# A change to a kernel

A Trainium2 kernel in raw Bass. Each change is traced through the code before it is run; then its result is given, and at the end why.

## The inputs

From the reference program:

~~~python
kernel_name = 'mk_vit_tower_cls_d1_tok_img768_r4_f1ec3d'
~~~

The reference program's inputs, by name, type and shape:

~~~text
x: float32 [64, 3, 96, 96]
cls_tok: float32 [1, 1, 192]
L0_tok_W: float32 [192, 768]
L0_tok_b: float32 [192]
L0_attn_qkv_w: float32 [576, 192]
L0_attn_qkv_b: float32 [576]
L0_attn_ln_g: float32 [192]
L0_attn_ln_b: float32 [192]
L0_ffn_f_know: float32 [128, 192, 128]
L0_ffn_r_know: float32 [128, 128, 192]
L0_ffn_W_fk: float32 [192, 64]
L0_ffn_b_fk: float32 [64]
L0_ffn_W_rk: float32 [192, 64]
L0_ffn_b_rk: float32 [64]
L0_ffn_emb_fk: float32 [128, 64]
L0_ffn_emb_rk: float32 [128, 64]
~~~

## The kernel

This version passes the check below. Parts that the changes do not touch are left out, as marked.

~~~python
import numpy as np
import concourse.bass as bass
from concourse import mybir
from contextlib import ExitStack
F32 = mybir.dt.float32
BF16 = mybir.dt.bfloat16
I32 = mybir.dt.int32
U32 = mybir.dt.uint32
ALU = mybir.AluOpType
ACT = mybir.ActivationFunctionType
AX = mybir.AxisListType
BATCH, CH, IMG, PATCH = 64, 3, 96, 16
HP = IMG // PATCH
TOK = HP * HP + 1
D = 192
DH = D // 2
HEADS, HD = 12, 16
# ... lines 18 to 20 left out
LN_EPS = 1e-5
BETA = 0.2
SCALE = HD ** -0.5
G_IMG = 8
GROUPS = BATCH // G_IMG
TILES = G_IMG // 2
SPAN = 64 + TOK
PAD = TOK + 2
SUB = G_IMG // 2 * CH * HP
LINE = PATCH * IMG
VG = 3
VGROUPS = HEADS // VG
VW = HD + 1
EXPERTS, RANK, DS, TOPK = 128, 128, 64, 4
TOKENS = BATCH * TOK
ROWS = 128
TTILES = -(-TOKENS // ROWS)
PTOK = TTILES * ROWS
LAST = TOKENS - (TTILES - 1) * ROWS
PAIRS = TTILES // 2
EARLY = (GROUPS - 1) * G_IMG * TOK // ROWS
MAX_BLOCKS = (PTOK * TOPK + EXPERTS * (ROWS - 1)) // ROWS
SB = 4
RING = 3
BODY = SB * RING
STEPS = -(-MAX_BLOCKS // BODY)
BLOCKS = STEPS * BODY
SLOTS = BLOCKS * ROWS
def tower(nc, x, cls_tok, tok_w, tok_b, qkv_w, qkv_b, ln_g, ln_b,
          f_know, r_know, w_fk, b_fk, w_rk, b_rk, emb_fk, emb_rk, out):
    ctx = ExitStack()
    with ctx:
        phase = [ctx]
        def sb(name, shape, dt=F32):
            return phase[0].enter_context(nc.sbuf_tensor(name, shape, dt))
        def sem(name):
            return ctx.enter_context(nc.semaphore(name))
        bank = [ctx.enter_context(nc.psum_tensor(f"bank{i}", [128, 512], F32)) for i in range(8)]
        h2_dram = nc.dram_tensor("h2_dram", [PTOK, D], F32, kind="Internal").ap()
        wide_dram = nc.dram_tensor("wide_dram", [SLOTS, D], F32, kind="Internal").ap()
        mid_dram = nc.dram_tensor("mid_dram", [SLOTS, RANK], F32, kind="Internal").ap()
        ident = sb("ident", [128, 128])
        ones = sb("ones", [128, 128])
        before = sb("before", [128, 128], BF16)
        after = sb("after", [128, 128], BF16)
# ... lines 66 to 78 left out
        tok_nat = sb("tok_nat", [DH, 2, CH * PATCH * PATCH])
        tok_wT = sb("tok_wT", [128, CH * HALVES, D])
        tok_bias = sb("tok_bias", [SPAN, D])
        qkv_nat = sb("qkv_nat", [DH, 6, D])
        w_qkT = sb("w_qkT", [DH, 2, 2 * HEADS, 2, HD])
        w_vT = sb("w_vT", [DH, 2, D])
        g_col = sb("g_col", [DH, 2])
        b_col = sb("b_col", [DH, 2])
# ... lines 87 to 99 left out
        embT = sb("embT", [DS, 2, EXPERTS])
        wr_nat = sb("wr_nat", [DH, 2, 2, DS])
        wrT = sb("wrT", [DS, 2, D])
        br_col = sb("br_col", [DS, 2])
# ... lines 104 to 112 stand in the diff
        owner = sb("owner", [1, 2, BLOCKS], I32)
        step_has = sb("step_has", [1, 2, STEPS])
        steps_f = sb("steps_f", [1, 2])
        steps_used = sb("steps_used", [1, 2], I32)
# ... lines 117 to 121 left out
        slots = sb("slots", [ROWS, TTILES, 2 * TOPK], I32)
        phase[0] = ExitStack()
        lines = [sb(f"lines{s}", [SUB, LINE]) for s in range(2)]
        patches = [sb(f"patches{s}", [SUB, HALVES, HP, 128]) for s in range(2)]
        pixT = sb("pixT", [128, HALVES, CH, G_IMG, 64])
# ... lines 127 to 130 left out
        va = sb("va", [SPAN, TILES])
        rr = sb("rr", [SPAN, TILES])
        rt = sb("rt", [SPAN, TILES])
        xn = sb("xn", [SPAN, TILES, D])
        xnT = sb("xnT", [DH, 2, G_IMG, TOK])
        xnT_rep = sb("xnT_rep", [DH, 2 * G_IMG, VG, TOK])
        qk_pad = sb("qk_pad", [128, 2 * QUADS * G_IMG, PAD])
        qk_sum = sb("qk_sum", [128, 2 * QUADS * G_IMG, TOK])
        qk = sb("qk", [128, 2 * QUADS, G_IMG, TOK])
        k_quad = sb("k_quad", [128, QUADS * G_IMG, HEADS_PER_QUAD, TOK])
        vals = sb("vals", [VG * TOK, G_IMG, VGROUPS, VG, VW])
        smax = sb("smax", [SPAN, 2, HEADS])
        probs = sb("probs", [SPAN, 2, HEADS, TOK])
        probsT = sb("probsT", [VG * TOK, 2, VGROUPS, SPAN])
        rsum = sb("rsum", [SPAN, HEADS])
        att = sb("att", [SPAN, HEADS, HD])
# ... lines 147 to 154 stand in the diff
        top8 = [sb(f"top8_{i}", [ROWS, 2, 8]) for i in range(2)]
        idx8 = [sb(f"idx8_{i}", [ROWS, 2, 8], U32) for i in range(2)]
        nmax = [sb(f"nmax{i}", [ROWS, 2]) for i in range(2)]
        etop = [sb(f"etop{i}", [ROWS, 2, TOPK]) for i in range(2)]
# ... lines 159 to 163 left out
        rank = sb("rank", [ROWS, TTILES, 2 * EXPERTS])
# ... lines 165 to 167 left out
        cum = sb("cum", [128, 2])
        base_c = sb("base_c", [128, 2])
        diag = sb("diag", [128, 2, 128])
        base_b = sb("base_b", [128, 2 * EXPERTS])
        passed = sb("passed", [128, 2, BLOCKS], BF16)
        srank = [sb(f"srank{i}", [ROWS, 2 * EXPERTS]) for i in range(2)]
        pick = sb("pick", [ROWS, 2 * TOPK, EXPERTS])
        phase[0].close()
        phase[0] = ExitStack()
        xs = [sb(f"xs{r}", [ROWS, SB, D]) for r in range(RING)]
        fw = [sb(f"fw{r}", [128, SB, 256]) for r in range(RING)]
        xsT = [sb(f"xsT{i}", [128, 256]) for i in range(2)]
        os_ = [sb(f"os{r}", [ROWS, SB, D]) for r in range(RING)]
        gat = [sb(f"gat{i}", [ROWS, TOPK, D]) for i in range(2)]
        comb = [sb(f"comb{i}", [ROWS, D]) for i in range(2)]
        phase[0].close()
        phase[0] = ctx
# ... lines 185 to 190 left out
        consts = sem("consts")
# ... lines 192 to 200 left out
        patch_done = sem("patch_done")
        patches_ready = sem("patches_ready")
        rep_ready = sem("rep_ready")
        st_ready = sem("st_ready")
# ... lines 205 to 210 stand in the diff
        top_ready = sem("top_ready")
        wt_step = sem("wt_step")
        slot_step = sem("slot_step")
        comb_step = [sem(f"comb_step{p}") for p in range(2)]
# ... lines 215 to 229 left out
        pT_copied = sem("pT_copied")
        pv_done = sem("pv_done")
        o_read = sem("o_read")
        h2_ready = sem("h2_ready")
# ... lines 234 to 239 stand in the diff
        x2T_copied = sem("x2T_copied")
        logit_filled = sem("logit_filled")
        logit_ready = sem("logit_ready")
        nmax_ready = sem("nmax_ready")
# ... lines 244 to 251 left out
        scattered = [sem(f"scattered{i}") for i in range(2)]
        xs_loaded = [[sem(f"xs_loaded{p}_{r}") for r in range(RING)] for p in range(2)]
        fw_loaded = [[sem(f"fw_loaded{p}_{r}") for r in range(RING)] for p in range(2)]
        t_filled = [sem(f"t_filled{p}") for p in range(2)]
        t_copied = [sem(f"t_copied{p}") for p in range(2)]
        y_filled = [sem(f"y_filled{p}") for p in range(2)]
        y_copied = [sem(f"y_copied{p}") for p in range(2)]
        y_stored = [[sem(f"y_stored{p}_{i}") for i in range(RING)] for p in range(2)]
        idx_ready = [sem(f"idx_ready{p}") for p in range(2)]
        gathered = [[sem(f"gathered{p}_{i}") for i in range(2)] for p in range(2)]
        comb_ready = [sem(f"comb_ready{p}") for p in range(2)]
        comb_out = [[sem(f"comb_out{p}_{i}") for i in range(2)] for p in range(2)]
# ... lines 264 to 267 left out
        f_view = f_know.rearrange("n (p j) r -> (n p) (j r)", j=2)
        r_view = r_know.rearrange("n r d -> (n r) d")
        SUPERS = STEPS * RING
        W_LOADS = 16
        PAIRED = 2 * PAIRS
        @block.sync
        def _(sp):
            sp.sem_inc(stored, 1)
            for i in range(2):
                sp.sem_inc(comb_out[1][i], 1)
            sp.dma_start(lines[0][:], lines_view[0:SUB, :]).then_inc(lines_loaded[0], 16)
            sp.dma_start(lines[1][:], lines_view[SUB:2 * SUB, :]).then_inc(lines_loaded[1], 16)
            n = 0
            sp.dma_start(tok_nat[:], tok_w.rearrange("(c p) k -> p c k", p=DH)).then_inc(tok_loaded, 16)
            for dst, src in (
# ... lines 283 to 294 left out
                sp.dma_start(dst, src, allow_slow_non_contiguous=True).then_inc(w_loaded, 16)
                n += 1
            sp.wait_ge(w_loaded, 16 * n)
            for a in range(2):
                sp.dma_start(tok_bias[64 * a:64 * a + 1, :], cls_tok[0]).then_inc(cls_loaded, 16)
            sp.wait_ge(consts, 1)
            sp.dma_start(h2_dram[TOKENS:PTOK, :], zeros[0:PTOK - TOKENS, 0:D]).then_inc(zeroed, 16)
            def zero_slots(g):
                for dram, width in ((wide_dram, D), (mid_dram, RANK)):
                    k = SLOTS * width // 128 // ZW // GROUPS
                    view = dram.rearrange("(p r) d -> p (r d)", p=128).rearrange("p (k z) -> p k z", z=ZW)
                    sp.dma_start(view[:, bass.ds(g * k, k), :], zeros[:, None, :].to_broadcast([128, k, ZW]))\
                      .then_inc(zeroed, 16)
            def store_group(g):
                sp.wait_ge(h2_ready, TILES * (g + 1))
                for a in range(2):
                    rows = h2_dram[bass.ds(g * G_IMG * TOK, G_IMG * TOK), :]
                    view = rows.rearrange("(t a n) d -> n t a d", a=2, n=TOK)
                    sp.dma_start(view[:, :, a, :], h2[64 * a:64 * a + TOK]).then_inc(stored, 16)
            def load_lines(g1):
                for s in range(2):
                    sp.wait_ge(patches_ready, 2 * (g1 - 1) + s + 1)
                    row = g1 * (2 * SUB) + s * SUB
                    sp.dma_start(lines[s][:], lines_view[bass.ds(row, SUB), :]).then_inc(lines_loaded[s], 16)
            load_lines(1)
            with sp.Fori(0, GROUPS - 2) as g:
                load_lines(g + 2)
                zero_slots(g)
# ... lines 323 to 366 stand in the diff
            with sp.Fori(0, PAIRS) as p:
                for i in range(2):
                    store_out(2 * p + i, i, ROWS)
            store_out(PAIRED, 0, LAST)
            for i in range(2):
                sp.wait_ge(comb_out[1][i], 16 * (PAIRS + (1 - i)) + 1)
        @block.gpsimd
        def _(pool):
# ... lines 375 to 379 left out
            pool.memset(zeros[:], 0.0).then_inc(consts, 1)
            link(pool.memset(ident[:], 0.0))
            link(pool.affine_select(out=ident[:], in_=ident[:], compare_op=ALU.not_equal, fill=1.0,
                                    base=0, pattern=[[-1, 128]], channel_multiplier=1))
            link(pool.iota(part_i[:], pattern=[[0, 1]], base=0, channel_multiplier=1))
            pool.memset(ones[:], 1.0).then_inc(consts, 1)
            def head_masks():
# ... lines 387 to 389 left out
                pool.affine_select(out=head_mask[:], in_=head_mask[:], compare_op=ALU.is_ge, fill=0.0,
                                   base=TOK - 1, pattern=[[TOK, VG], [0, VW]], channel_multiplier=-1)\
                    .then_inc(consts, 1)
            def routing_constants():
# ... lines 394 to 407 left out
                pool.memset(zeros_bf[:], 0.0).then_inc(consts, 1)
            def regroup(g1, s):
                pool.wait_ge(lines_loaded[s], 16 * (g1 + 1))
                take(pool)
                if not (isinstance(g1, int) and g1 == 0):
                    pool.wait_ge(ring_filled, 10 * (g1 - 1) + 2 * s + 2)
                    take(pool)
                for half in range(HALVES):
                    w = LINE // HALVES
                    src = lines[s][:, half * w:(half + 1) * w].rearrange("q (r w c) -> q w r c", r=8, c=PATCH)
# ... lines 418 to 420 left out
            def group(g, more):
                pool.wait_ge(h_ready, 2 * (g + 1))
                pool.wait_ge(res_used, g + 1)
                pool.tensor_tensor(h_res[:], h[:], v_bias[:, None, :].to_broadcast([SPAN, TILES, D]),
                                   ALU.add).then_inc(res_ready, 1)
                n = QUADS * G_IMG
                for k in range(2):
# ... lines 428 to 431 left out
                    pool.tensor_tensor(qk_sum[:, q * n:(q + 1) * n, :], v[:, :, 0:TOK], v[:, :, 2:PAD],
                                       ALU.add).then_inc(sums_ready, 1)
# ... lines 434 to 446 left out
            pool.wait_ge(zeroed, 16 * (1 + 2 * GROUPS))
            def scatter_x2(t, i):
                pool.wait_ge(slot_ready, t + 1)
                take(pool)
                for e in range(TOPK):
                    pool.indirect_dma_start(wide_dram, bass.IndirectOffsetOnAxis(ap=slot_now[i][:, e:e + 1], axis=0),
                                            x2t[i][:], None).then_inc(scattered[i], 16)
# ... lines 454 to 457 left out
            def expert_rows(layer):
                width = (RANK, D)[layer]
                used = pool.value_load(steps_used[0:1, layer:layer + 1], min_val=1, max_val=STEPS)
                with pool.Fori(0, STEPS) as s, pool.If(s < used):
                    for r in range(RING):
                        pool.wait_ge(y_copied[layer], s * (BODY // 2) + 2 * r + 4)
                        rows = wide_dram[bass.ds((s * RING + r) * (SB * ROWS), SB * ROWS), 0:width]
                        pool.dma_start(rows.rearrange("(k p) d -> p k d", p=ROWS), os_[r][:, :, 0:width])\
                            .then_inc(y_stored[layer][r], 16)
                for r in range(RING):
                    pool.wait_ge(y_stored[layer][r], used * 16)
# ... lines 469 to 479 left out
            def scatter_mid(t, i, k):
                pool.wait_ge(comb_ready[0], t + 1)
                take(pool)
                for e in range(TOPK):
                    pool.indirect_dma_start(
                        mid_dram, bass.IndirectOffsetOnAxis(ap=slot_put[i][:, TOPK + e:TOPK + e + 1], axis=0),
                        comb[i][:, 0:RANK], None).then_inc(comb_out[0][i], 16)
# ... lines 487 to 498 left out
            for i in range(2):
                pool.wait_ge(gathered[1][i], 64 * (PAIRS + (1 - i)))
        @block.tensor
        def _(pe):
            pe.sem_inc(x2T_filled, 2)
            pe.sem_inc(p_transposed, 2)
            pe.sem_inc(hot_used, 2)
            for layer in range(2):
                pe.sem_inc(y_filled[layer], 2 * RING)
            fills = [0]
            fill_banks = [bank[(3, 4, 6, 7)[n % 4]] for n in range(15)] + [bank[7], bank[0], bank[1]]
            def filled(ins):
# ... lines 511 to 572 left out
            def to_pixels(g1, u0):
                for s in range(2):
                    pe.wait_ge(patches_ready, 2 * g1 + s + 1)
# ... lines 576 to 582 left out
            def embed(g1, j, first):
                f, t = divmod(j, 2)
                if j == 0:
                    pe.wait_ge(ring_emptied, 10 * g1 + 4 + 2)
                if t == 0 and not first:
                    pe.wait_ge(v_masked, 4 * g1 - 1 + f)
# ... lines 589 to 680 left out
            pe.wait_ge(consts, 2)
# ... lines 682 to 695 left out
            pe.wait_ge(consts, 4)
            pe.wait_ge(o_read, TILES * GROUPS + 1)
            pe.wait_ge(scores_read, TILES * GROUPS + 2)
            pe.matmul(bank[4][:, 0:256], zeros_bf[:, 0:128], zeros_bf[:], start=True, stop=False,
                      skip_group_check=True)
            def route_transpose(t, i):
                pe.wait_ge(x2t_ready, t + 1)
# ... lines 703 to 706 left out
                last.then_inc(x2T_filled, 1)
# ... lines 708 to 714 left out
            def route(t, i, then):
                pe.wait_ge(hot_ready, t + 1)
                for e in range(TOPK):
                    last = pe.matmul(bank[4][:, 0:256], before[:], hot[i][:, :, e, :], start=False, stop=False,
                                     skip_group_check=True)
                last.then_inc(rank_filled, 1)
                if then is not None:
                    route_transpose(then, i)
                pe.wait_ge(rank_copied, t + 1)
                for e in range(TOPK):
                    last = pe.matmul(bank[4][:, 0:256], after[:], hot[i][:, :, e, :], start=False, stop=False,
                                     skip_group_check=True)
                last.then_inc(hot_used, 1)
                if then is not None:
                    route_logits(then, i)
# ... lines 730 to 732 left out
            with pe.Fori(0, PAIRS - 1) as p:
                for i in range(2):
                    route(2 * p + i, i, 2 * p + 2 + i)
            route(PAIRED - 2, 0, PAIRED)
            route(PAIRED - 1, 1, None)
            route(PAIRED, 0, None)
            pe.wait_ge(plan_ev, 1)
            for r in range(2):
                last = pe.matmul(bank[5][:, r:r + 1], upto[:], nblk[:, r:r + 1], start=True, stop=True)
            last.then_inc(plan_ps, 1)
            pe.wait_ge(plan_ev, 2)
            for r in range(2):
                last = pe.matmul(bank[6][:, r * 128:(r + 1) * 128], ones[:], diag[:, r, :], start=True, stop=True)
            last.then_inc(plan_ps, 1)
            pe.wait_ge(plan_ev, 3)
            for r in range(2):
                last = pe.matmul(bank[7][0:1, r * BLOCKS:(r + 1) * BLOCKS], ones_bf[:], passed[:, r, :],
                                 start=True, stop=True)
            last.then_inc(plan_ps, 1)
            pe.wait_ge(plan_ev, 4)
            def experts(layer):
                parts = (2, 1)[layer]
                kp = (DH, RANK)[layer]
# ... lines 756 to 776 stand in the diff
                            pe.wait_ge(y_copied[layer], s * (BODY // 2) + n // 2 + 1)
                        pe.wait_ge(t_copied[layer], s * BODY + n + 3)
                        dst = bank[2 + (n // 2) % 2][:, (k % 2) * 256:(k % 2) * 256 + width]
                        for j in range(parts):
                            w = fw[r][0:kp, k, j * 128:(j + 1) * 128] if layer == 0 else fw[r][:, k, 0:D]
                            last = pe.matmul(dst, xsT[n % 2][0:kp, j * ROWS:(j + 1) * ROWS], w,
                                             start=j == 0, stop=j == parts - 1)
                        if k % 2 == 1:
                            last.then_inc(y_filled[layer], 1)
            experts(0)
            experts(1)
        @block.scalar
        def _(act):
# ... lines 790 to 793 left out
            for layer in range(2):
                act.sem_inc(t_copied[layer], 2)
            act.wait_ge(consts, 1)
            for a, n, w in ((pixT[:].rearrange("p a b c d -> p (a b c) d"), HALVES * CH * G_IMG, 64),
                            (qk_pad[:], 2 * QUADS * G_IMG, PAD),
                            (k_quad[:].rearrange("p a b c -> p (a b) c"), QUADS * G_IMG * HEADS_PER_QUAD, TOK)):
# ... lines 800 to 802 left out
            def pixels(g1, u0):
                for u in range(4):
                    s, half = divmod(u, 2)
                    act.wait_ge(ring_filled, u0 + u + 1)
                    if u == 0 and not (isinstance(g1, int) and g1 == 0):
                        act.wait_ge(patch_done, 2 * g1)
                    src = bank[u % 2][:, 0:HP * SUB].rearrange("p (k b n) -> p k b n", k=CH, b=4)
                    dst = pixT[:, half, :, s * 4:(s + 1) * 4, 1:TOK]
                    act.activation(dst, src, ACT.Copy).then_inc(ring_emptied, 1)
            def projections(g):
                for f in range(2):
                    act.wait_ge(xn_transposed, 2 * g + f + 1)
                    src = bank[2 + 3 * f][0:DH, :].rearrange("p (k a n) -> p k a n", k=2, a=4)[:, :, :, 0:TOK]
                    act.activation(xnT[:, :, 4 * f:4 * f + 4, :], src, ACT.Copy).then_inc(xnT_copied, 1)
                act.wait_ge(xnT_copied, 2 * (g + 1))
                act.activation(xnT_rep[:], xnT[:].rearrange("p k (i o) n -> p (k i) o n", o=1)
                               .to_broadcast([DH, 2 * G_IMG, VG, TOK]), ACT.Copy).then_inc(rep_ready, 1)
# ... lines 820 to 829 left out
            def quads(g):
                act.wait_ge(cat_ready, 2 * g + 3)
                for hh in range(HEADS_PER_QUAD):
                    rows = slice(32 * hh, 32 * hh + 32)
# ... lines 834 to 844 left out
            def attention(g, more):
                projections(g)
                quads(g)
                if more:
# ... lines 849 to 859 left out
            with act.Fori(0, GROUPS - 1) as g:
                attention(g, True)
            attention(GROUPS - 1, False)
            def route_T(t, i):
                act.wait_ge(x2T_filled, t + 3)
                act.activation(x2T[i][:].rearrange("p j n -> p (j n)"), bank[i][0:DH, 0:2 * ROWS], ACT.Copy)\
                   .then_inc(x2T_copied, 1)
            def route_exp(t, i):
                act.wait_ge(nmax_ready, t + 1)
                for r in range(2):
                    act.activation(escr[i][:, r, :], logit[i][:, r, :], ACT.Exp, bias=nmax[i][:, r:r + 1],
                                   accum_out=zsum[i][:, r:r + 1])
                    last = act.activation(etop[i][:, r, :], top8[i][:, r, 0:TOPK], ACT.Exp,
                                          bias=nmax[i][:, r:r + 1])
                last.then_inc(exp_done, 1)
            def route_rank(t, i):
# ... lines 876 to 895 stand in the diff
                used = act.value_load(steps_used[0:1, layer:layer + 1], min_val=1, max_val=STEPS)
                with act.Fori(0, STEPS) as s, act.If(s < used):
                    for n in range(BODY):
                        act.wait_ge(t_filled[layer], s * BODY + n + 1)
                        act.activation(xsT[n % 2][0:kp, 0:cols], bank[n % 2][0:kp, 0:cols], ACT.Copy)\
                           .then_inc(t_copied[layer], 1)
            act.wait_ge(plan_ev, 4)
            experts(0)
            experts(1)
        @block.vector
        def _(dve):
# ... lines 907 to 911 left out
            dve.sem_inc(cat_ready, 2)
            dve.sem_inc(scores_read, 2)
            dve.sem_inc(o_read, 1)
            dve.sem_inc(res_used, 1)
# ... lines 916 to 932 stand in the diff
            link(dve.tensor_scalar(tmp_col[:], neigh[:], 0.0, SCALE * (1 + BETA), ALU.is_equal, ALU.mult))
            link(dve.scalar_tensor_tensor(qk_scale[:, 0:1], neigh[:], -SCALE * BETA, tmp_col[:], ALU.mult, ALU.add))
            link(dve.memset(qk_scale[:, 1:2], 1.0))
            fills = [0]
            fill_banks = [bank[(3, 4, 6, 7)[n % 4]] for n in range(15)] + [bank[7], bank[0], bank[1]]
# ... lines 938 to 944 left out
            for c in range(6):
                b = got()
                for j in range(2):
                    if c < 4:
                        src = b[0:DH, j * DH:(j + 1) * DH].rearrange("p (n o k) -> p n o k", o=1, k=HD)
                        last = dve.tensor_copy(w_qkT[:, j, c * 6:(c + 1) * 6], src.to_broadcast([DH, 6, 2, HD]))
                    else:
                        last = dve.tensor_copy(w_vT[:, j, (c - 4) * DH:(c - 3) * DH], b[0:DH, j * DH:(j + 1) * DH])
# ... lines 953 to 956 left out
            link(dve.tensor_tensor(emb_sq[:], emb[:], emb[:], ALU.mult))
            link(dve.tensor_reduce(emb_n2[:], emb_sq[:], axis=AX.X, op=ALU.add))
            link(dve.tensor_scalar(emb_a[:], emb_n2[:], 1e-30, None, ALU.max))
            inverse_root(emb_y[:], emb_a[:], emb_t[:], emb_y_step, 0)
            link(dve.tensor_tensor(emb_n1[:], emb_n2[:], emb_y[:], ALU.mult))
            link(dve.tensor_scalar(emb_n1[:], emb_n1[:], 1e-8, None, ALU.add))
# ... lines 963 to 972 left out
            for j in range(2):
                dve.tensor_scalar(w_qkT[:, j].rearrange("p a b c -> p (a b c)"),
                                  w_qkT[:, j].rearrange("p a b c -> p (a b c)"), g_col[:, j:j + 1], None, ALU.mult)
                dve.tensor_scalar(w_vT[:, j, :], w_vT[:, j, :], g_col[:, j:j + 1], None, ALU.mult)
            dve.wait_ge(consts, 3)
            for m in range(G_IMG):
# ... lines 979 to 981 left out
            for b, v in ((bank[3], 1.0), (bank[4], 0.0), (bank[6], 0.0)):
# ... lines 983 to 986 left out
            def embedded(g1, f):
                dve.wait_ge(patch_done, 2 * g1 + f + 1)
                if f == 0 and not (isinstance(g1, int) and g1 == 0):
                    dve.wait_ge(res_ready, g1)
                dve.tensor_tensor(h[:, 2 * f:2 * f + 2, :],
                                  bank[2 + 3 * f][0:SPAN, 0:2 * D].rearrange("p (t d) -> p t d", t=2),
                                  tok_bias[:, None, :].to_broadcast([SPAN, 2, D]), ALU.add).then_inc(h_ready, 1)
                dve.wait_ge(h_ready, 2 * g1 + f + 1)
                take(dve)
                for j in range(2 * f, 2 * f + 2):
                    last = dve.bn_stats(st[:, j, :], h[:, j, :])
                if f == 1:
                    last.then_inc(st_ready, 1)
            def variance(g1):
                dve.wait_ge(st_ready, 3 * g1 + 1)
                take(dve)
                for j in range(TILES):
                    last = dve.bn_aggr(mv[:, j, :], st[:, j, :])
# ... lines 1005 to 1013 stand in the diff
                    dve.tensor_scalar(xn[:, j, :], h[:, j, :], mv[:, j, 0:1], rr[:, j:j + 1],
                                      ALU.subtract, ALU.mult).then_inc(xn_ready, 1)
            def values(g, f):
                mask = head_mask[:, None, :, 0:HD].to_broadcast([VG * TOK, 2 * VGROUPS, VG, HD])
                dve.wait_ge(v_filled, 4 * g + f + 1)
                src = bank[2 + 3 * (f % 2)][0:VG * TOK, 0:2 * D]
                dve.tensor_tensor(vals[:, 2 * f:2 * f + 2].rearrange("p m a b c -> p (m a) b c")[:, :, :, 0:HD],
                                  src.rearrange("p (a b c) -> p a b c", b=VG, c=HD), mask, ALU.mult)\
                   .then_inc(v_masked, 1)
            def cat(g, k):
                n = QUADS * G_IMG
                q = 1 - k
                dve.wait_ge(sums_ready, 2 * g + k + 1)
                dve.scalar_tensor_tensor(
                    qk[:, q * QUADS:(q + 1) * QUADS].rearrange("p a b c -> p (a b) c"),
                    qk_sum[:, q * n:(q + 1) * n, :], neigh[:, 0:1], qk_pad[:, q * n:(q + 1) * n, 1:1 + TOK],
                    ALU.mult, ALU.add).then_inc(cat_ready, 1)
            def softmax_in(g, j):
                b = bank[4 + 2 * (j % 2)]
# ... lines 1033 to 1039 left out
            def finish(g, j):
                dve.wait_ge(pv_done, TILES * g + j + 1)
                o = bank[3][0:SPAN, 256:256 + HEADS * VW].rearrange("p (a b) -> p a b", b=VW)
                dve.reciprocal(rsum[:], o[:, :, HD]).then_inc(fin_step, 1)
                dve.wait_ge(fin_step, TILES * g + j + 1)
                dve.tensor_tensor(att[:], o[:, :, 0:HD], rsum[:, :, None].to_broadcast([SPAN, HEADS, HD]),
                                  ALU.mult).then_inc(o_read, 1)
# ... lines 1047 to 1049 left out
                    dve.wait_ge(stored, 32 * g + 1)
                dve.tensor_tensor(h2[:, j, :], att[:].rearrange("p a b -> p (a b)"), h_res[:, j, :], ALU.add)\
                   .then_inc(h2_ready, 1)
                if j == TILES - 1:
# ... lines 1054 to 1070 stand in the diff
                if more:
                    embedded(g + 1, 1)
                softmax_in(g, 3)
# ... lines 1074 to 1089 stand in the diff
            b = got()
            dve.tensor_copy(r_bias[:], b[:, 0:256]).then_inc(setup_ev, 1)
# ... lines 1092 to 1117 stand in the diff
                dve.tensor_tensor(logit[i][:].rearrange("p r n -> p (r n)"), bank[2 + i][:, 0:256], r_bias[:],
                                  ALU.add).then_inc(logit_ready, 1)
                if weigh:
                    weight_sum(t - 1, 1 - i)
# ... lines 1122 to 1129 left out
                dve.tensor_scalar(nmax[i][:], top8[i][:, :, 0], -1.0, None, ALU.mult).then_inc(nmax_ready, 1)
# ... lines 1131 to 1136 left out
                dve.tensor_copy(idxf[:, bass.ds(t, 1)].rearrange("p t r k -> p (t r) k"), idx8[i][:, :, 0:TOPK])\
# ... lines 1138 to 1142 left out
                dve.tensor_tensor(
                    hot[i][:].rearrange("p r k n -> p (r k) n"),
                    iota_n[:, None, :].to_broadcast([ROWS, 2 * TOPK, EXPERTS]),
                    idxf[:, bass.ds(t, 1)].rearrange("p t r k -> p (t r k)")[:, :, None].to_broadcast([ROWS, 2 * TOPK, EXPERTS]),
                    ALU.is_equal).then_inc(hot_ready, 1)
            def weight_sum(t, i):
                dve.wait_ge(exp_done, t + 3)
                dve.tensor_reduce(s4[i][:], etop[i][:], axis=AX.X, op=ALU.add).then_inc(wt_step, 1)
            def weight_den(t, i):
                dve.wait_ge(wt_step, 4 * t + 1)
                dve.scalar_tensor_tensor(den[i][:], zsum[i][:], 1e-8, s4[i][:], ALU.mult, ALU.add).then_inc(wt_step, 1)
            def weight_inv(t, i):
                dve.wait_ge(wt_step, 4 * t + 2)
                dve.reciprocal(iden[i][:], den[i][:]).then_inc(wt_step, 1)
            def weight(t, i):
# ... lines 1158 to 1171 stand in the diff
                part(PAIRED, 0)
            dve.wait_ge(hot_used, TTILES + 2)
            cnt = bank[4][:, 0:256].rearrange("p (r n) -> p r n", r=2)
            link(dve.tensor_tensor(diag[:], cnt, ident[:, None, :].to_broadcast([128, 2, 128]), ALU.mult))
            link(dve.tensor_reduce(cum[:], diag[:], axis=AX.X, op=ALU.add))
            link(dve.tensor_scalar(cnt_i[:], cum[:], float(ROWS - 1), None, ALU.add))
# ... lines 1178 to 1181 left out
            link(dve.tensor_copy(cum[:], bank[5][:, 0:2]))
            link(dve.tensor_tensor(base_c[:], cum[:], nblk[:], ALU.subtract))
            link(dve.tensor_scalar(base_c[:], base_c[:], float(ROWS), None, ALU.mult))
            for r in range(2):
                last = dve.tensor_scalar(diag[:, r, :], ident[:], base_c[:, r:r + 1], None, ALU.mult)
# ... lines 1187 to 1191 left out
            link(dve.tensor_copy(base_b[:], bank[6][:, 0:256]))
            dve.wait_ge(plan_ps, 3)
            link(dve.tensor_scalar(owner[:].rearrange("p r b -> p (r b)"), bank[7][0:1, 0:2 * BLOCKS],
                                   float(EXPERTS - 1), None, ALU.min))
            link(dve.tensor_scalar(step_has[:], bank[7][0:1, 0:2 * BLOCKS].rearrange("p (r s n) -> p r s n", r=2, n=BODY)[:, :, :, 0],
                                   float(EXPERTS), None, ALU.is_lt))
            link(dve.tensor_reduce(steps_f[:], step_has[:], axis=AX.X, op=ALU.add))
            dve.tensor_copy(steps_used[:], steps_f[:]).then_inc(plan_ev, 1)
            def slot(t, i, k):
                dve.tensor_tensor(srank[i][:], rank[:, bass.ds(t, 1), :].rearrange("p a b -> p (a b)"), base_b[:],
                                  ALU.add).then_inc(slot_step, 1)
# ... lines 1203 to 1212 left out
                dve.tensor_copy(slots[:, bass.ds(t, 1), :].rearrange("p a b -> p (a b)"), slotf[i][:]).then_inc(slot_step, 1)
                if not (isinstance(k, int) and k == 0):
                    dve.wait_ge(scattered[i], 64 * k)
# ... lines 1216 to 1223 left out
            def combine(layer, t, i, k):
                width = (RANK, D)[layer]
                dve.wait_ge(gathered[layer][i], 64 * k)
                w = wts[:, bass.ds(t, 1)].rearrange("p t r k -> p (t r k)")
                for e in range(TOPK):
# ... lines 1229 to 1232 left out
                    else:
                        prev = h2r[:, bass.ds(t, 1), :].rearrange("p t d -> p (t d)") if e == 0 else acc[i][:, (e - 1) % 2, 0:width]
                        dst = comb[i][:, 0:width] if e == TOPK - 1 else acc[i][:, e % 2, 0:width]
                        if e == TOPK - 1:
                            if layer == 1:
                                dve.wait_ge(comb_out[1][i], 16 * (k - 1) + 1)
                            elif not (isinstance(k, int) and k == 1):
                                dve.wait_ge(comb_out[0][i], 64 * (k - 1))
                            if layer == 0:
                                dve.tensor_copy(slot_put[i][:], slots[:, bass.ds(t, 1), :].rearrange("p a b -> p (a b)"))
                        ins = dve.scalar_tensor_tensor(dst, g, we, prev, ALU.mult, ALU.add)
# ... lines 1244 to 1246 left out
                    else:
                        ins.then_inc(comb_ready[layer], 1)
# ... lines 1249 to 1265 left out
            def experts(layer):
                width = (RANK, D)[layer]
                used = dve.value_load(steps_used[0:1, layer:layer + 1], min_val=1, max_val=STEPS)
                def step(s):
                    for q in range(BODY // 2):
                        r = q // 2
                        dve.wait_ge(y_filled[layer], s * (BODY // 2) + q + 1 + 2 * RING)
                        if q % 2 == 0 and not isinstance(s, int):
                            dve.wait_ge(y_stored[layer][r], 16 * s)
                        src = bank[2 + q % 2][:].rearrange("p (k w) -> p k w", k=2)[:, :, 0:width]
# ... lines 1276 to 1300 left out
~~~

## The check

Each version is built for the chip and then run in the instruction-level simulator with its race detector on. The run must end, and the outputs must be finite and agree with the reference within bounds. A version can fail by a data race, a semaphore race, a deadlock, NaN or inf, wrong values, a read of memory that it has not written, or a refusal by the build. The simulator fills memory that was never written with NaN and refuses most reads of bytes that still belong to an earlier tile.

## Change 1, to the kernel above

~~~diff
--- before.py
+++ after.py
@@ -104,9 +104,12 @@
         r_mat = sb("r_mat", [DH, 2, 2 * EXPERTS])
         r_bias = sb("r_bias", [128, 2 * EXPERTS])
         h2r = sb("h2r", [ROWS, TTILES, D])
-        st2 = sb("st2", [ROWS, TTILES, 6])
         mv2 = sb("mv2", [ROWS, TTILES, 2])
         rs2 = sb("rs2", [ROWS, TTILES])
+        st2 = sb("st2", [ROWS, TTILES, 6])
+        va2 = sb("va2", [ROWS, TTILES])
+        rt2 = sb("rt2", [ROWS, TTILES])
+        nb2 = sb("nb2", [ROWS, TTILES])
         x2t = [sb(f"x2t{i}", [ROWS, D]) for i in range(2)]
         idxf = sb("idxf", [ROWS, TTILES, 2, TOPK])
         wts = sb("wts", [ROWS, TTILES, 2, TOPK])
@@ -147,8 +150,6 @@
         h2 = sb("h2", [SPAN, TILES, D])
         phase[0].close()
         phase[0] = ExitStack()
-        va2 = sb("va2", [ROWS, TTILES])
-        rt2 = sb("rt2", [ROWS, TTILES])
         x2T = [sb(f"x2T{i}", [DH, 2, ROWS]) for i in range(2)]
         logit = [sb(f"logit{i}", [ROWS, 2, EXPERTS]) for i in range(2)]
         escr = [sb(f"escr{i}", [ROWS, 2, EXPERTS]) for i in range(2)]
@@ -205,6 +206,7 @@
         rr_step = sem("rr_step")
         emb_y_step = sem("emb_y_step")
         rs2_step = sem("rs2_step")
+        nb2_ready = sem("nb2_ready")
         taken = sem("taken")
         smax_ready = sem("smax_ready")
         fin_step = sem("fin_step")
@@ -234,6 +236,7 @@
         stored = sem("stored")
         h2r_loaded = sem("h2r_loaded")
         st2_ready = sem("st2_ready")
+        va2_step = sem("va2_step")
         x2t_ready = sem("x2t_ready")
         idx_done = sem("idx_done")
         x2T_filled = sem("x2T_filled")
@@ -323,44 +326,55 @@
                 store_group(g)
             zero_slots(GROUPS - 2)
             store_group(GROUPS - 2)
-            zero_slots(GROUPS - 1)
             h2_tiles = h2_dram.rearrange("(t p) d -> p t d", p=ROWS)
             sp.wait_ge(stored, 32 * (GROUPS - 1) + 1)
             sp.dma_start(h2r[:, 0:EARLY, :], h2_tiles[:, 0:EARLY, :]).then_inc(h2r_loaded, 16)
+            zero_slots(GROUPS - 1)
             store_group(GROUPS - 1)
             sp.wait_ge(h2r_loaded, 16)
             sp.wait_ge(stored, 32 * GROUPS + 1)
             sp.wait_ge(zeroed, 16 * (1 + 2 * GROUPS))
             sp.dma_start(h2r[:, EARLY:, :], h2_tiles[:, EARLY:, :]).then_inc(h2r_loaded, 16)
-            def expert_loads(layer):
+            def expert_loads(layer, filled):
                 src = (wide_dram, mid_dram)[layer]
                 width = (D, RANK)[layer]
                 used = sp.value_load(steps_used[0:1, layer:layer + 1], min_val=1, max_val=STEPS)
-                with sp.Fori(0, STEPS) as s, sp.If(s < used):
+                def owners(s):
                     _, experts = nc.values_load_multi_w_load_instructions(
                         owner[0:1, layer, bass.ds(s * BODY, BODY)], engines=[mybir.EngineType.SP],
                         min_val=0, max_val=EXPERTS - 1,
                         skip_runtime_bounds_check_because="owner is clamped to the experts where it is computed")
+                    return experts
+                def load_rows(s, r):
+                    rows = src[bass.ds((s * RING + r) * (SB * ROWS), SB * ROWS), :]
+                    sp.dma_start(xs[r][:, :, 0:width], rows.rearrange("(k p) d -> p k d", p=ROWS))\
+                      .then_inc(xs_loaded[layer][r], 16)
+                def load_weights(experts, r):
+                    for k in range(SB):
+                        e = experts[r * SB + k]
+                        if layer == 0:
+                            sp.dma_start(fw[r][0:DH, k, :], f_view[bass.ds(e * DH, DH), :])\
+                              .then_inc(fw_loaded[0][r], 16)
+                        else:
+                            sp.dma_start(fw[r][:, k, 0:D], r_view[bass.ds(e * RANK, RANK), :])\
+                              .then_inc(fw_loaded[1][r], 16)
+                experts = owners(0)
+                for r in range(RING):
+                    load_weights(experts, r)
+                for i in range(2):
+                    sp.wait_ge(filled[i], 64 * (PAIRS + (1 - i)))
+                for r in range(RING):
+                    load_rows(0, r)
+                with sp.Fori(0, STEPS - 1) as s, sp.If(s + 1 < used):
+                    experts = owners(s + 1)
                     for r in range(RING):
-                        sp.wait_ge(y_filled[layer], 2 * (s * RING + r) + 2)
-                        rows = src[bass.ds((s * RING + r) * (SB * ROWS), SB * ROWS), :]
-                        sp.dma_start(xs[r][:, :, 0:width], rows.rearrange("(k p) d -> p k d", p=ROWS))\
-                          .then_inc(xs_loaded[layer][r], 16)
-                        for k in range(SB):
-                            e = experts[r * SB + k]
-                            if layer == 0:
-                                sp.dma_start(fw[r][0:DH, k, :], f_view[bass.ds(e * DH, DH), :])\
-                                  .then_inc(fw_loaded[0][r], 16)
-                            else:
-                                sp.dma_start(fw[r][:, k, 0:D], r_view[bass.ds(e * RANK, RANK), :])\
-                                  .then_inc(fw_loaded[1][r], 16)
+                        sp.wait_ge(y_filled[layer], 2 * (s * RING + r) + 2 + 2 * RING)
+                        load_rows(s + 1, r)
+                        load_weights(experts, r)
             sp.wait_ge(plan_ev, 4)
-            for i in range(2):
-                sp.wait_ge(scattered[i], 64 * (PAIRS + (1 - i)))
-            expert_loads(0)
-            for i in range(2):
-                sp.wait_ge(comb_out[0][i], 64 * (PAIRS + (1 - i)))
-            expert_loads(1)
+            expert_loads(0, scattered)
+            sp.wait_ge(comb_ready[0], 1)
+            expert_loads(1, comb_out[0])
             def store_out(t, i, n):
                 sp.wait_ge(comb_ready[1], t + 1)
                 sp.dma_start(out[bass.ds(t * ROWS, n), :], comb[i][0:n, :]).then_inc(comb_out[1][i], 16)
@@ -756,21 +770,24 @@
                 width = (RANK, D)[layer]
                 filled_ = t_filled[layer]
                 used = pe.value_load(steps_used[0:1, layer:layer + 1], min_val=1, max_val=STEPS)
+                def transposed(s, n):
+                    r, k = divmod(n, SB)
+                    if k == 0:
+                        pe.wait_ge(xs_loaded[layer][r], 16 * (s + 1))
+                    pe.wait_ge(t_copied[layer], s * BODY + n + 1)
+                    for j in range(parts):
+                        src = xs[r][:, k, j:D:2] if layer == 0 else xs[r][:, k, 0:RANK]
+                        last = pe.transpose(bank[n % 2][0:kp, j * ROWS:(j + 1) * ROWS], src, ident[:])
+                    last.then_inc(filled_, 1)
+                transposed(0, 0)
                 with pe.Fori(0, STEPS) as s, pe.If(s < used):
-                    def transposed(n):
-                        r, k = divmod(n, SB)
-                        if k == 0:
-                            pe.wait_ge(xs_loaded[layer][r], 16 * (s + 1))
-                        pe.wait_ge(t_copied[layer], s * BODY + n + 1)
-                        for j in range(parts):
-                            src = xs[r][:, k, j:D:2] if layer == 0 else xs[r][:, k, 0:RANK]
-                            last = pe.transpose(bank[n % 2][0:kp, j * ROWS:(j + 1) * ROWS], src, ident[:])
-                        last.then_inc(filled_, 1)
-                    transposed(0)
                     for n in range(BODY):
                         r, k = divmod(n, SB)
                         if n + 1 < BODY:
-                            transposed(n + 1)
+                            transposed(s, n + 1)
+                        else:
+                            with pe.If(s + 1 < used):
+                                transposed(s + 1, 0)
                         if k == 0:
                             pe.wait_ge(fw_loaded[layer][r], 16 * SB * (s + 1))
                         if k % 2 == 0:
@@ -876,20 +893,32 @@
                 act.wait_ge(rank_filled, t + 1)
                 act.activation(rank[:, bass.ds(t, 1), :].rearrange("p a b -> p (a b)"), bank[4][:, 0:256],
                                ACT.Copy).then_inc(rank_copied, 1)
+            def route_x2(t, i):
+                act.wait_ge(x2T_filled, t + 1)
+                act.activation(x2t[i][:], h2r[:, bass.ds(t, 1), :].rearrange("p t d -> p (t d)"), ACT.Identity,
+                               bias=nb2[:, bass.ds(t, 1)], scale=rs2[:, bass.ds(t, 1)]).then_inc(x2t_ready, 1)
+            def route(t, i, transposed, normalised):
+                route_exp(t, i)
+                route_rank(t, i)
+                if transposed is not None:
+                    route_T(transposed, i)
+                if normalised is not None:
+                    route_x2(normalised, i)
+            act.wait_ge(nb2_ready, 1)
+            for i in range(2):
+                route_x2(i, i)
             for i in range(2):
                 route_T(i, i)
-            with act.Fori(0, PAIRS - 1) as p:
+                route_x2(2 + i, i)
+            act.wait_ge(nb2_ready, 2)
+            with act.Fori(0, PAIRS - 2) as p:
                 for i in range(2):
-                    route_exp(2 * p + i, i)
-                    route_rank(2 * p + i, i)
-                    route_T(2 * p + 2 + i, i)
-            route_exp(PAIRED - 2, 0)
-            route_rank(PAIRED - 2, 0)
-            route_T(PAIRED, 0)
-            route_exp(PAIRED - 1, 1)
-            route_rank(PAIRED - 1, 1)
-            route_exp(PAIRED, 0)
-            route_rank(PAIRED, 0)
+                    route(2 * p + i, i, 2 * p + 2 + i, 2 * p + 4 + i)
+            route(PAIRED - 4, 0, PAIRED - 2, PAIRED)
+            route(PAIRED - 3, 1, PAIRED - 1, None)
+            route(PAIRED - 2, 0, PAIRED, None)
+            route(PAIRED - 1, 1, None, None)
+            route(PAIRED, 0, None, None)
             def experts(layer):
                 cols = (256, 128)[layer]
                 kp = (DH, RANK)[layer]
@@ -916,17 +945,22 @@
             dve.sem_inc(logit_ready, 2)
             for layer in range(2):
                 dve.sem_inc(y_copied[layer], 2)
-            def inverse_root(y, a, t, steps, n):
+            def root_guess(y, a, steps):
                 dve.tensor_scalar(y.bitcast(I32), a.bitcast(I32), -0.5, float(0x5f3759df), ALU.mult, ALU.add)\
                    .then_inc(steps, 1)
+            def root_newton(y, a, t, steps, n, i):
+                dve.wait_ge(steps, n + 3 * i + 1)
+                dve.tensor_tensor(t, y, y, ALU.mult).then_inc(steps, 1)
+                dve.wait_ge(steps, n + 3 * i + 2)
+                dve.scalar_tensor_tensor(t, t, -0.5, a, ALU.mult, ALU.mult).then_inc(steps, 1)
+                dve.wait_ge(steps, n + 3 * i + 3)
+                dve.scalar_tensor_tensor(y, t, 1.5, y, ALU.add, ALU.mult).then_inc(steps, 1)
+            ROOT = 10
+            def inverse_root(y, a, t, steps, n):
+                root_guess(y, a, steps)
                 for i in range(3):
-                    dve.wait_ge(steps, n + 3 * i + 1)
-                    dve.tensor_tensor(t, y, y, ALU.mult).then_inc(steps, 1)
-                    dve.wait_ge(steps, n + 3 * i + 2)
-                    dve.scalar_tensor_tensor(t, t, -0.5, a, ALU.mult, ALU.mult).then_inc(steps, 1)
-                    dve.wait_ge(steps, n + 3 * i + 3)
-                    dve.scalar_tensor_tensor(y, t, 1.5, y, ALU.add, ALU.mult).then_inc(steps, 1)
-                dve.wait_ge(steps, n + 10)
+                    root_newton(y, a, t, steps, n, i)
+                dve.wait_ge(steps, n + ROOT)
             dve.wait_ge(consts, 2)
             link(dve.tensor_scalar(part_b[:], part_i[:], 4, 1, ALU.logical_shift_right, ALU.bitwise_and))
             link(dve.tensor_copy(neigh[:], part_b[:]))
@@ -1005,9 +1039,12 @@
                 last.then_inc(st_ready, 1)
                 dve.wait_ge(st_ready, 3 * g1 + 2)
                 dve.tensor_scalar(va[:], mv[:, :, 1], 1 + LN_EPS, LN_EPS * LN_EPS, ALU.mult, ALU.add).then_inc(st_ready, 1)
+                dve.wait_ge(st_ready, 3 * (g1 + 1))
+                root_guess(rr[:], va[:], rr_step)
+            def newton(g1, i):
+                root_newton(rr[:], va[:], rt[:], rr_step, ROOT * g1, i)
             def normalise(g1):
-                dve.wait_ge(st_ready, 3 * (g1 + 1))
-                inverse_root(rr[:], va[:], rt[:], rr_step, 10 * g1)
+                dve.wait_ge(rr_step, ROOT * (g1 + 1))
                 for j in range(TILES):
                     if j == 0 and not (isinstance(g1, int) and g1 == 0):
                         dve.wait_ge(xn_transposed, 2 * g1)
@@ -1054,17 +1091,19 @@
                     dve.wait_ge(h2_ready, TILES * (g + 1))
                     dve.sem_inc(res_used, 1)
             def attention(g, more):
-                if not more:
-                    dve.wait_ge(h2r_loaded, 16)
-                    for t in range(EARLY):
-                        dve.bn_stats(st2[:, t, :], h2r[:, t, :])
                 cat(g, 0)
                 values(g, 0)
                 cat(g, 1)
-                for f in range(1, G_IMG // 2):
-                    values(g, f)
+                values(g, 1)
+                if not more:
+                    dve.wait_ge(h2r_loaded, 16)
+                    token_stats(0, EARLY // 2)
+                values(g, 2)
+                values(g, 3)
                 softmax_in(g, 0)
                 softmax_in(g, 1)
+                if not more:
+                    token_stats(EARLY // 2, EARLY)
                 if more:
                     embedded(g + 1, 0)
                 softmax_in(g, 2)
@@ -1074,16 +1113,38 @@
                 finish(g, 0)
                 if more:
                     variance(g + 1)
+                    newton(g + 1, 0)
                 finish(g, 1)
+                if more:
+                    newton(g + 1, 1)
                 finish(g, 2)
                 if more:
+                    newton(g + 1, 2)
                     normalise(g + 1)
+                else:
+                    token_factors(0, EARLY, 0)
                 finish(g, 3)
+            def token_stats(lo, hi):
+                for t in range(lo, hi):
+                    dve.bn_stats(st2[:, t, :], h2r[:, t, :]).then_inc(st2_ready, 1)
+            def token_factors(lo, hi, part):
+                dve.wait_ge(st2_ready, hi)
+                for t in range(lo, hi):
+                    last = dve.bn_aggr(mv2[:, t, :], st2[:, t, :])
+                last.then_inc(va2_step, 1)
+                dve.wait_ge(va2_step, 2 * part + 1)
+                dve.tensor_scalar(va2[:, lo:hi], mv2[:, lo:hi, 1], LN_EPS, None, ALU.add).then_inc(va2_step, 1)
+                dve.wait_ge(va2_step, 2 * part + 2)
+                inverse_root(rs2[:, lo:hi], va2[:, lo:hi], rt2[:, lo:hi], rs2_step, ROOT * part)
+                dve.scalar_tensor_tensor(nb2[:, lo:hi], mv2[:, lo:hi, 0], -1.0, rs2[:, lo:hi], ALU.mult, ALU.mult)\
+                   .then_inc(nb2_ready, 1)
             embedded(0, 0)
             embedded(0, 1)
             b = got()
             dve.tensor_copy(embT[:].rearrange("p r d -> p (r d)"), b[0:DS, 0:256]).then_inc(setup_ev, 1)
             variance(0)
+            for i in range(3):
+                newton(0, i)
             normalise(0)
             b = got()
             dve.tensor_copy(r_mat[:].rearrange("p j n -> p (j n)"), b[0:DH, 0:512]).then_inc(setup_ev, 1)
@@ -1092,26 +1153,10 @@
             with dve.Fori(0, GROUPS - 1) as g:
                 attention(g, True)
             attention(GROUPS - 1, False)
-            dve.wait_ge(h2r_loaded, 32)
-            for t in range(EARLY, TTILES):
-                last = dve.bn_stats(st2[:, t, :], h2r[:, t, :])
-            last.then_inc(st2_ready, 1)
-            dve.wait_ge(st2_ready, 1)
-            for t in range(TTILES):
-                last = dve.bn_aggr(mv2[:, t, :], st2[:, t, :])
-            last.then_inc(st2_ready, 1)
-            dve.wait_ge(st2_ready, 2)
-            dve.tensor_scalar(va2[:], mv2[:, :, 1], LN_EPS, None, ALU.add).then_inc(st2_ready, 1)
-            dve.wait_ge(st2_ready, 3)
-            inverse_root(rs2[:], va2[:], rt2[:], rs2_step, 0)
-            dve.wait_ge(consts, 4)
             def normalised(t, i):
                 return dve.tensor_scalar(x2t[i][:], h2r[:, bass.ds(t, 1), :].rearrange("p t d -> p (t d)"),
                                          mv2[:, bass.ds(t, 1), 0:1].rearrange("p t o -> p (t o)"),
                                          rs2[:, bass.ds(t, 1)], ALU.subtract, ALU.mult)
-            def route_x2(t, i):
-                dve.wait_ge(x2T_filled, t + 1)
-                normalised(t, i).then_inc(x2t_ready, 1)
             def route_top(t, i, weigh):
                 dve.wait_ge(logit_filled, t + 1)
                 dve.wait_ge(exp_done, t + 1)
@@ -1158,14 +1203,14 @@
                 dve.wait_ge(wt_step, 4 * t + 3)
                 dve.tensor_tensor(wts[:, bass.ds(t, 1)].rearrange("p t r k -> p (t r) k"), etop[i][:],
                                   iden[i][:, :, None].to_broadcast([ROWS, 2, TOPK]), ALU.mult).then_inc(wt_step, 1)
-            for i in range(2):
-                route_x2(i, i)
+            dve.wait_ge(consts, 4)
             route_top(0, 0, False)
-            route_x2(2, 0)
+            dve.wait_ge(h2r_loaded, 32)
+            token_stats(EARLY, TTILES)
+            token_factors(EARLY, TTILES, 1)
             with dve.Fori(0, PAIRS - 1) as p:
                 for i in range(2):
                     route_top(2 * p + 1 + i, 1 - i, True)
-                    route_x2(2 * p + 3 + i, 1 - i)
             route_top(PAIRED - 1, 1, True)
             route_top(PAIRED, 0, True)
             for part in (weight_sum, weight_den, weight_inv, weight):
~~~

### Trace

1. Hunks in order.
- Allocation: `st2` moves; `va2`, `rt2`, `nb2` become permanent; `va2`/`rt2` leave the second phase.
- New semaphores `nb2_ready`, `va2_step`.
- SP: the early `h2r` load goes before the last `zero_slots`. `expert_loads` takes `filled`: weights into `fw` first, then the wait on `scattered` or `comb_out[0]`, then `xs`; the rest are loaded one step ahead.
- PE: `transposed(s + 1, 0)` moves into the previous step, banks 0/1.
- ACT: `route_x2` writes `x2t` using `nb2` and `rs2`.
- DVE: the root is split into `root_guess` and `root_newton`; `token_stats` and `token_factors` run in two parts; `route_x2` is dropped.

2. Sizes. TOK = 37, TOKENS = 2368, TTILES = 19, PAIRS = 9, PAIRED = 18, EARLY = 2072 // 128 = 16. MAX_BLOCKS = 25984 // 128 = 203, STEPS = 17, BLOCKS = 204.

3. Do the split root counts agree? `root_guess` gives 1 and three `root_newton` give 9, so 10 = ROOT. For g1 = 0 the waits are 1, 2, 3, then 4 to 6, then 7 to 9, and `normalise` waits for 10. For g1 = 7 they start at 71 and end at 80. `variance` waits for `3 * (g1 + 1)` before the guess reads `va`. The counts agree.

4. Token statistics. Part 0 does 16 `bn_stats`, each incrementing `st2_ready`, and waits for 16; part 1 waits for 19. `va2_step` is 1, 2, then 3, 4. `rs2_step` reaches 10, then 20. `nb2` is computed after the wait for `n + ROOT`, so `rs2` has landed. The first `h2r` load is gated by `h2r_loaded` 16, and SP itself waits for 16 before starting the second, so no mixture of the two DMAs can meet the DVE wait.

5. Can ACT and DVE deadlock in routing? ACT runs x2(0), x2(1), T(0), x2(2), T(1), x2(3), then waits for `nb2_ready` 2. `x2T_filled` starts at 2, so x2(2) needs transpose 0 (value 3) and x2(3) needs transpose 1 (value 4). DVE's `route_top(0, 0, False)` needs logits 0, which follow T(0), then it waits for `h2r_loaded` 32 and computes part 1. None of these waits needs ACT's `route_exp(0)`. In the loop, p = 0, i = 0 gives T(2), needing 5, and x2(4), needing 5; PE's `route(0, 0, 2)` supplies transpose 2 from an `x2t_ready` already at 3. The last loop trip, p = 6, normalises tiles 16 and 17; the tail normalises 18. All 19 are covered once. PE's opening routing lines are left out, but the printed waits form no cycle.

6. `route_x2` operands: an SBUF input with [128, 1] bias and scale pointers is what the Trainium skill's ScalarE page allows, func(scale·in + bias). The bias is −mean·rs2, so the value matches subtract-then-multiply. The read of `h2r` is covered by `nb2_ready`, which follows the DVE's wait on the load.

7. Routing now begins before `stored` has finished for group 7. Does a second-phase write hit `h2` while SP stores it? In the first phase `lines`, `patches` and `pixT` take 36864 bytes; with `h`, `h_res`, `xn`, the `qk` buffers and the rest, `h2` starts near 105 KB from the phase base. The second phase spans roughly 40 KB. `x2T` and `logit` fall in the first 4096 bytes, on `lines[0]`, whose last reader precedes the PE work that ACT and DVE wait for. There is no overlap with `h2`.

8. Expert pipeline. `y_filled` starts at 6. SP's wait `2 * (s * RING + r) + 2 + 2 * RING` is 8 at s = 0, r = 0, both pairs of that ring slot having been multiplied. At s = 15, r = 2 it is 102, which is that slot's finish. `owners(s + 1)` goes at most to 16, within 17 steps. PE's prefetch `transposed(s + 1, 0)` waits for `t_copied` 12(s + 1) + 1; with the initial 2, the copy of n = 10 of step s has been done, the last reader of bank 0. With `used` = 1 the loop does nothing and step 0 was loaded outside. These agree.

9. Now the early weights. Which bytes does `fw` occupy, and who still uses them? The third phase reuses the same base after `phase[0].close()`. `xs` is 3 × 4 × 192 × 4 = 9216 bytes. `fw` is 3 × 4 × 256 × 4 = 12288, so it covers 9216 to 21504.

10. The second phase from the same base: `x2T` 2048, `logit` 2048, `escr` 2048, `top8` 128, `idx8` 128, `nmax` 16, `etop` 64, a sum of 6480. Lines 159 to 163 are left out. `hot` is a BF16-sized operand beside `before`, 2 × 2048 bytes if it is among them, and the small sums `zsum`, `s4`, `den` and `iden` add tens of bytes. `rank` is 19 × 256 × 4 = 19456 bytes, so it starts between about 6.5 KB and 10.7 KB and ends between about 26 KB and 30 KB. Even an FP32 `hot` would start it below 15 KB. Avoiding `fw` would need over 15000 bytes in those five lines. `fw` and `rank` therefore share several kilobytes on partitions 0 to 95.

11. Who reads `rank` after that point? DVE's `slot`: `dve.tensor_tensor(srank[i][:], rank[:, bass.ds(t, 1), :]..., base_b[:], ALU.add)`, for all 19 tiles. It follows `dve.tensor_copy(steps_used[:], steps_f[:]).then_inc(plan_ev, 1)`, the fourth `plan_ev`. With `rank` near 10.6 KB, tiles 0 to about 10 lie in `fw`, 1024 bytes each.

12. What orders SP's write? SP does `sp.wait_ge(plan_ev, 4)`, then `expert_loads(0, scattered)`, which loads `steps_used` and the owners and then runs `load_weights(experts, r)` for r = 0, 1, 2: twelve DMAs `fw[r][0:DH, k, :]`. Only afterwards comes `sp.wait_ge(filled[i], 64 * (PAIRS + (1 - i)))`. The removed order had both `scattered` waits before any load, and those imply that every `slot` had finished, since each scatter waits for `slot_ready`. Now nothing lies between `plan_ev` 4 and the `fw` DMA. SP is its own queue, so no program order with DVE helps.

13. Is it real in time? Each `slot` has a chain of steps with waits, and from k = 1 it also waits for `scattered[i]` at 64·k, so tiles 2 to 10 read `rank` only after earlier scatters. The weight DMAs, about two microseconds each, run at once. The write thus meets unread rank rows. Correcting any idea that only `xs` needed the wait: `fw` needs it too, because of `rank`.

14. Layer 1: `sp.wait_ge(comb_ready[0], 1)` follows `gathered`, which follows all `y_stored` of layer 0, so PE has finished reading `fw`. That place is ordered.

15. Weighing. The counts, the routing chain and the layer 1 prefetch close. The layer 0 weight prefetch writes `fw` over `rank` with no ordering against DVE's `slot` reads. The detector should report this unordered pair first; corrupted slot numbers would be a later consequence. The remaining doubt is the hidden allocation lines. The forecast is a data race in SBUF.

Verdict before the run: it fails with a data race (chance of passing: 7 in 100).

### Result

The version failed with a data race.

~~~text
RaceCondition: Single-core race (core 0)
WRITE(fw0) without proper synchronization with prior op READ(rank) which is DVE instruction #778, but this WRITE is only synchronized with DVE instructions through #777. The current op is SDMA packets on HWDGE queue of SP (qSPDynamicHW) engines 0,1,2,3,4,5,6,7,8,9,10,11,12,13,14,15 (#68 on engine 0).
Prior Instruction I-3401 : DVE TensorTensor out=[dt.float32@srank0_set:[[256, 128], [1, 256]]] in=[dt.float32@rank_set:[[4864, 128], [1, 256]], dt.float32@base_b_set:[[256, 128], [1, 256]]] op=AluOpType.add  update:S[slot_step]++1
Current Instruction I-208 :  SP DMACopy out=[dt.float32@fw0_set+256:[[1024, 96], [1, 256]], R64[SP_bcreg0_lo:SP_bcreg0_hi]] in=[dt.float32@in_L0_ffn_f_know_set:R[SP_tmp_206][[256, 96], [1, 256]], R64[SP_bcreg0_lo:SP_bcreg0_hi]] queue=qSPDynamicHW mode=Copy oob_is_err=True cce_op=AluOpType.bypass single_packet=False ant_dge_precooked=True  update:S[fw_loaded0_0]+=16
~~~

## Trying a fix

Steps 9 to 12 found this: current I-208 is SP's `fw0` load, queue entry #68 on engine 0; prior I-3401 is `slot`'s read of `rank`, DVE #778, with synchronisation only through #777. Giving `fw` bytes outside the second phase keeps the early load.

~~~diff
--- before.py
+++ after.py
@@ -150,4 +150,6 @@
         h2 = sb("h2", [SPAN, TILES, D])
         phase[0].close()
+        phase[0] = ctx
+        fw = [sb(f"fw{r}", [128, SB, 256]) for r in range(RING)]
         phase[0] = ExitStack()
         x2T = [sb(f"x2T{i}", [DH, 2, ROWS]) for i in range(2)]
@@ -177,5 +179,4 @@
         phase[0] = ExitStack()
         xs = [sb(f"xs{r}", [ROWS, SB, D]) for r in range(RING)]
-        fw = [sb(f"fw{r}", [128, SB, 256]) for r in range(RING)]
         xsT = [sb(f"xsT{i}", [128, 256]) for i in range(2)]
         os_ = [sb(f"os{r}", [ROWS, SB, D]) for r in range(RING)]
~~~

`fw` now takes the 12288 bytes of `lines`, whose last readers precede `plan_ev` 4, and both later phases start above it. The second phase then ends near 52 to 56 KB, still below `h2` near 105 KB. The third keeps its total. The risk is a shifted routing buffer meeting a late first-phase access, or a fault hidden in the expert loops; the printed waits order both, so a pass is likely. Chance of passing: 85 in 100.

The patched version passed the check.

The pass bears out that giving `fw` bytes outside the second phase cures the fault in the simulator; it was not run on a chip. No load or wait moved. The price is 12288 bytes that the second phase can no longer use. "The third keeps its total" is false: its own buffers fall from 40448 to 28160 bytes, while its end stays put. The 52 to 56 KB end rests on left-out lines. So do "whose last readers precede `plan_ev` 4" and "the printed waits order both": the line in which `regroup` reads `lines`, its calls and PE's opening routing lines are not printed, so for these the pass is the support.

## Why change 1 failed

The rule comes from the code and the message: a write to bytes reused from a closed allocation phase must be ordered after their last use there, here a read on another engine. In the passing kernel both `scattered` waits stood ahead of `expert_loads(0)`; they imply that every `slot` had run, and so ordered the weight load too.

A chip could be harmed too: only a semaphore wait would order SP's DMA after the DVE's reads, and weights landing on unread `rank` rows would give wrong slot numbers (not run).

The trace in hindsight. Steps 9 to 12 decided it.

Step 13 is false in "tiles 2 to 10 read `rank` only after earlier scatters": in `slot` the `srank` add stands before `dve.wait_ge(scattered[i], 64 * k)`, so by the printed lines tile 2 reads ahead of its wait and only tiles from 3 on follow one, if the left-out calls of `slot` take the tiles in turn. The finding does not depend on it.

Step 10 guessed at `hot` in left-out lines. The message settles the overlap and fits a start of `rank` near 10.6 KB: the write at element 256 is the k = 1 block, bytes 10240 to 11264, likely over tile 0.

Steps 5, 8 and 14 (routing, pipeline, layer 1) are supported by the pass of the patched version, for the simulator only; step 14 rested partly on left-out gather lines. Step 7 placed the second phase at the old base; the patched version moves it up by 12288 bytes, and its pass shows no conflict there.

To carry over. When a load is moved ahead of a wait, check by address what its destination shares with a closed allocation phase, and whether that wait was also what ordered the load after the old buffer's last use.
